# A change to a kernel

A Trainium2 kernel in raw Bass. Each change is traced through the code before it is run; then its result is given, and at the end why.

## The inputs

The reference program's inputs, by name, type and shape:

~~~text
x: float32 [1250, 512]
src: int32 [20000]
dst: int32 [20000]
edge_weight: float32 [20000]
node_vec1: float32 [1250, 1]
L0_gnn_W: float32 [512, 512]
L1_gnn_f_w1: float32 [64, 16]
L1_gnn_f_b1: float32 [16]
L1_gnn_f_w2: float32 [16, 16]
L1_gnn_f_b2: float32 [16]
L1_gnn_s1_w: float32 [4, 16, 512]
L1_gnn_s1_b: float32 [4, 512]
L1_gnn_b1_w: float32 [4, 16, 512]
L1_gnn_b1_b: float32 [4, 512]
L1_gnn_wq: float32 [4, 512, 512]
L1_gnn_bq: float32 [4, 512]
L1_gnn_wk: float32 [4, 512, 512]
L1_gnn_bk: float32 [4, 512]
L1_gnn_wv: float32 [4, 512, 512]
L1_gnn_bv: float32 [4, 512]
L1_gnn_wo: float32 [4, 512, 512]
L1_gnn_bo: float32 [4, 512]
L1_gnn_s2_w: float32 [4, 16, 512]
L1_gnn_s2_b: float32 [4, 512]
L1_gnn_b2_w: float32 [4, 16, 512]
L1_gnn_b2_b: float32 [4, 512]
L1_gnn_m_w1: float32 [4, 512, 512]
L1_gnn_m_b1: float32 [4, 512]
L1_gnn_m_w2: float32 [4, 512, 512]
L1_gnn_m_b2: float32 [4, 512]
L2_gnn_eps: float32 [1]
L2_gnn_W1: float32 [512, 512]
L2_gnn_b1: float32 [512]
L2_gnn_gamma1: float32 [512]
L2_gnn_beta1: float32 [512]
L2_gnn_W2: float32 [512, 512]
L2_gnn_b2: float32 [512]
L2_gnn_gamma2: float32 [512]
L2_gnn_beta2: float32 [512]
L3_gnn_Ws: float32 [8, 512, 64]
L3_gnn_Wb: float32 [8, 64]
L3_gnn_a_w: float32 [8, 128]
L3_gnn_a_b: float32 [8]
~~~

## The kernel

This version passes the check below. Parts that the changes do not touch are left out, as marked.

~~~python
from contextlib import ExitStack
import numpy as np
import concourse.bass as bass
from concourse import mybir
ALU = mybir.AluOpType
ACT = mybir.ActivationFunctionType
AX = mybir.AxisListType
F32 = mybir.dt.float32
F32R = mybir.dt.float32r
BF16 = mybir.dt.bfloat16
F16 = mybir.dt.float16
I32 = mybir.dt.int32
NODES, DIM, EDGES = 1250, 512, 20000
TILE = 125
TILES = NODES // TILE
# ... lines 16 to 22 left out
CHUNKS = DIM // 128
# ... lines 24 to 27 left out
LAYERS1, HEADS1, HDIM1 = 4, 4, 128
# ... lines 29 to 32 left out
def packer(nc, start):
    at = [start]
    def place(name, shape, dtype):
        size = int(np.prod(shape[1:])) * (2 if dtype in (BF16, F16) else 4)
        t = nc.alloc_sbuf_tensor_at(name, shape, dtype, offset=SBUF_BASE + at[0])
        at[0] += -(-size // 32) * 32
        return t
    return place
def edge_layer(nc, fx, psum, src, dst, weight, count_rows, x, log_rows, w0, noise, f_w1, f_b1, f_w2, f_b2, bq, bk, b1):
    with ExitStack() as ctx:
        def sem(name):
            return ctx.enter_context(nc.semaphore(name))
# ... lines 45 to 57 left out
        kept = packer(nc, CONDS_AT + 5024)("counts_by_target_rows", [128, 2, NODES], F32)
# ... lines 59 to 69 left out
        place = packer(nc, VALUES_AT + 5248)
# ... lines 71 to 73 left out
        w_sb = [place(f"first_weight_{c}", [128, DIM], F32) for c in range(2)]
# ... lines 75 to 81 left out
        w_sb.append(place("first_weight_2", [128, DIM], F32))
        w_sb.append(packer(nc, CONDS_AT + 5024 + 10016)("first_weight_3", [128, DIM], F32))
        place = packer(nc, WORK_AT + TILES * DIM * 4)
        phase = place("noise_phase", [2 * FREQS, NODES], F32)
        turns = place("noise_turns", [2 * FREQS, NODES], F32)
        inner = packer(nc, WORK_AT + TILES * DIM * 4)("condition_inner", [COND, NODES], F32)
        absent = packer(nc, WORK_AT + TILES * DIM * 4 + 5024)("absent_counts", [128, TILES, 128], F32)
# ... lines 89 to 146 left out
        def _(sp):
# ... lines 148 to 156 left out
            sp.dma_start(phase[:, :], noise.rearrange("n a -> a n").broadcast_to([2 * FREQS, NODES])).then_inc(n_loaded, 16)
# ... lines 158 to 168 left out
            for q in range(GROUPS0):
                sp.wait_ge(unturn, 3 * q + 3)
                sp.dma_start(count_rows[q * 128:(q + 1) * 128, :], kept[:, q % 2, :]).then_inc(fx.counts_kept[q % 2], 16)
# ... lines 172 to 193 left out
        def _(dve):
# ... lines 195 to 293 left out
            def log_group(q):
# ... lines 295 to 299 left out
                dve.scalar_tensor_tensor(counts, counts, HDIM1 ** 0.5, absent[0:TILE], ALU.mult, ALU.add).then_inc(log_ready, 1)
            begin = load(dve, 0, 0)
            for b in range(BANDS):
                end, skew = load(dve, 1, b), load(dve, 2, b)
                with dve.Fori(begin, end) as n:
# ... lines 305 to 308 left out
                    for k in range(SETS):
                        dve.wait_ge(oh_free, n * SETS + (k + 1))
                        if k == 0:
                            v.tensor_tensor(plain, ids[0:TILE, b * BAND:(b + 1) * BAND].unsqueeze(1).broadcast_to([TILE, SETS, BAND]),
                                            cols[0:TILE, 1, bass.ds(t, SETS)].unsqueeze(2).broadcast_to([TILE, SETS, BAND]),
# ... lines 314 to 316 left out
                        if k == 0:
                            dve.wait_ge(band_half, n + 1)
                            v.tensor_tensor(
                                station[0:TILE, bass.ds(at, 1), :, 1:SPAN, :].rearrange("p a q k j -> p (a q) k j"),
                                plain.unsqueeze(2).broadcast_to([TILE, SETS, 3, BAND]),
                                parts[0:TILE, bass.ds(t, SETS), :].unsqueeze(3).broadcast_to([TILE, SETS, 3, BAND]),
# ... lines 323 to 453 left out
        def _(act):
            act.wait_ge(consts, 3)
            for k in range(SETS):
                nc.scalar.activation(kept[0:1, 0, k:k + 1], ones[0:1, 0:1], ACT.Copy).then_inc(oh_free, 1)
            act.wait_ge(ready, 1)
            def copy_unit(q, u):
# ... lines 460 to 463 left out
                nc.scalar.activation(kept[:, q % 2, 4 * u * TILE:4 * u * TILE + n], TURN_BANK[:, 0:n], ACT.Copy).then_inc(unturn, 1)
# ... lines 465 to 512 left out
SLOT_B_AT = SLOT_A_AT + 4 * 5024
VALUES_AT = SLOT_B_AT + 4 * 5024
WORK_AT = VALUES_AT + TILES * DIM * 4
WORK_SIZE = 33280
HEADW_AT = WORK_AT + WORK_SIZE
CONDS_AT = HEADW_AT + 8192
FIXED_AT = CONDS_AT + 5024 + 4096 + 4096 + 4096
LAST_AT = WORK_AT + TILES * DIM * 4 + 640
ROW_TAIL = 2 * CHUNKS * DIM * 4
PI = float(np.pi)
SPLIT_ROWS, LOW_ROWS = 48, 32
UNIT3 = HDIM1 ** 0.5
BEND3 = 0.8 * UNIT3
class LastWeights:
    def __init__(self, nc):
        place = packer(nc, WORK_AT + TILES * DIM * 4)
        self.bias_a = place("score_bias_row", [128, HEADS3], F32)
        place = packer(nc, LAST_AT)
        self.w_sb = place("projection_weights", [128, CHUNKS, DIM], F32)
        self.row_b = place("projection_bias_row", [128, DIM], F32)
        self.score_w = place("score_weights", [128, CHUNKS, SPLIT_ROWS], F32)
        self.score_b = place("score_biases", [128, SPLIT_ROWS], F32)
        self.score_rows = packer(nc, HEADW_AT + TILES * DIM * 4)("score_vector_rows", [128, 2, DIM], F32)
        self.logs = packer(nc, SLOT_A_AT)("logs_by_source", [128, TILES, NODES], F32)
        self.mask = packer(nc, HEADW_AT)("absent_edges_by_target", [128, TILES, NODES], BF16)
class Fixed:
    def __init__(self, nc):
        place = packer(nc, FIXED_AT)
        self.passed = nc.alloc_semaphore("waits_passed")
        self.counts_kept = [nc.alloc_semaphore(f"counts_kept_{k}") for k in range(2)]
        self.logs_kept = nc.alloc_semaphore("logs_kept")
        self.ident = place("identity", [128, 128], F32)
        self.ones = place("all_ones", [128, 128], F32)
        self.eps = place("norm_eps", [128, 1], F32)
        self.tiny = place("log_floor", [128, 1], F32)
        self.stats = place("norm_stats", [128, 2, 6], F32)
        self.moments = place("norm_moments", [128, 2, 2], F32)
        self.std = place("norm_std", [128, 2], F32)
        self.rstd = place("norm_rstd", [128, 2], F32)
        self.shift = place("norm_shift", [128, 2], F32)
        self.qkb = place("head_biases", [128, 3, LAYERS1 * HEADS1], F32)
        self.peak = place("row_peaks", [128, 2, 2], F32)
        self.mass = place("row_masses", [128, TILES, 3], F32)
        self.nodes = packer(nc, WORK_AT)("nodes", [128, TILES, DIM], F32)
        self.count_src = packer(nc, LOGS_AT)("counts", [128, TILES, WIDE], F32)
        self.count_dst = packer(nc, LOGS_AT)("counts_by_target", [128, TILES, WIDE], F32)
        self.before = packer(nc, HEADW_AT)("layer_input", [128, TILES, DIM], F32)
        self.weight_src = packer(nc, TURNED_AT)("weights", [128, TILES, WIDE], F32)
        self.cond = packer(nc, CONDS_AT)("condition_parts", [96, NODES], F32R)
        place = packer(nc, VALUES_AT + 2 * CHUNKS * DIM * 4 + 2944)
        self.factor = place("diagonal_factor", [128, 2], F32)
        self.diagonal = place("diagonal", [128, TILE], F32)
ROW_PARTS = ((0, 112), (112, TILE))
def wait_apart(eng, fx, sem, value):
    eng.wait_ge(sem, value)
    eng.sem_inc(fx.passed, 1)
def norm_stats(dve, fx, at, rows, own, own_value, var_ready):
    dve.bn_stats(fx.stats[0:TILE, at, :], rows).then_inc(own, 1)
    wait_apart(dve, fx, own, own_value)
    dve.bn_aggr(fx.moments[0:TILE, at, :], fx.stats[0:TILE, at, :]).then_inc(var_ready, 1)
def norm_std(nc, fx, at, std_ready):
    nc.scalar.activation(fx.std[0:TILE, at:at + 1], fx.moments[0:TILE, at, 1:2], ACT.Sqrt,
                         bias=fx.eps[0:TILE, :]).then_inc(std_ready, 1)
def norm_rows(dve, fx, at, out, rows, own, own_value):
    dve.reciprocal(fx.rstd[0:TILE, at:at + 1], fx.std[0:TILE, at:at + 1]).then_inc(own, 1)
    dve.wait_ge(own, own_value)
    return dve.tensor_scalar(out, rows, fx.moments[0:TILE, at, 0:1], fx.rstd[0:TILE, at:at + 1],
                             ALU.subtract, ALU.mult)
def three(pe, out, left, right, first, last):
    (lh, ll), (rh, rl) = left, right
    pe.matmul(out, lh, rh, start=first, stop=False, skip_group_check=True)
    pe.matmul(out, lh, rl, start=False, stop=False, skip_group_check=True)
    return pe.matmul(out, ll, rh, start=False, stop=last, skip_group_check=True)
def second_layer(nc, fx, psum, spill, count_rows, next_eps, wq, wk, wv, wo, m1, m2, bv, bo, b2, s1, sb1, t1, tb1, s2, sb2, t2, tb2):
    with ExitStack() as ctx:
        def sem(name):
            return ctx.enter_context(nc.semaphore(name))
        EARLY = 4
        place = packer(nc, TURNED_AT)
        y_h = place("turned_high", [128, CHUNKS, NODES], F32R)
        y_l = place("turned_low", [128, CHUNKS, NODES], F32R)
        slot_weights, slot_row, attended, other_first, queries, keys = [], [], [], [], [], []
        for q, at in (("a", SLOT_A_AT), ("b", SLOT_B_AT)):
            place = packer(nc, at)
            slot_weights.append([place(f"slot_{q}_{p}", [128, CHUNKS, DIM], F32R) for p in ("high", "low")])
            slot_row.append(place(f"slot_{q}_bias_row", [128, DIM], F32))
            place = packer(nc, at)
            attended.append(place(f"attended_turned_{q}", [128, HEADS1 - 1, NODES], F32))
            other_first.append([place(f"other_first_keys_{q}_{p}", [128, CUTS[0][1]], F32R) for p in ("high", "low")])
            place = packer(nc, at)
            queries.append([place(f"queries_{q}_{p}", [128, NODES], F32R) for p in ("high", "low")])
            keys.append([[place(f"keys_{q}_{k}_{p}", [128, z - a], F32R) for p in ("high", "low")] for k, (a, z) in enumerate(CUTS)])
# ... lines 605 to 610 stand in the diff
        vf = place("value_rows", [128, 2, DIM], F32)
        place = packer(nc, WORK_AT)
        prob = place("probabilities", [128, 2, NODES], F32)
        pt = place("turned_probability_parts", [128, 2, 2 * TILES, 128], BF16)
        place = packer(nc, WORK_AT + TILES * DIM * 4)
        parts = place("probability_parts", [128, 2, 2 * TILES, 128], BF16)
        other_last = [place(f"other_last_keys_{p}", [128, NODES - CUTS[2][0]], F32R) for p in ("high", "low")]
        early = packer(nc, HEADW_AT)("early_rows", [128, EARLY, DIM], F32)
        hw = packer(nc, HEADW_AT)("head_weights", [128, 2, 2, CHUNKS, HDIM1], F32R)
        place = packer(nc, CONDS_AT + 5024)
        sw = place("condition_weight_parts", [96, 2, DIM], F32R)
        raw = place("condition_weights", [32, 2, DIM], F32)
        stage = place("weight_stage", [128, 2, DIM], F32)
        pair_y = (y_h, y_l)
        def sem(name):
            return ctx.enter_context(nc.semaphore("L1_" + name))
        raw_loaded = sem("raw_loaded")
        conds_ready = sem("conds_ready")
        cond_own = sem("cond_own")
        stage_w0 = sem("stage_w0")
        stage_w1 = sem("stage_w1")
        split_high = sem("split_high")
        w_ready = sem("w_ready")
        bias_loaded = sem("bias_row_loaded")
        x_spilled = sem("x_spilled")
        x_early = sem("x_early")
        x_back = [sem(f"x_back_{k}") for k in range((TILES - EARLY) // 2)]
        mod_ready = sem("mod_ready")
        stats_own = sem("stats_own")
        var_ready = sem("var_ready")
        std_ready = sem("std_ready")
        finish_own = sem("finish_own")
        rstd_own = sem("rstd_own")
        y_ready = sem("y_ready")
        y_turned = sem("y_turned")
        y_high = sem("y_high")
        y_low = sem("y_low")
        v_prod = sem("v_prod")
        v_copied = sem("v_copied")
        v_sum = sem("v_sum")
        v_high = sem("v_high")
        v_low = sem("v_low")
        proj_prod = sem("proj_prod")
        proj_high = sem("proj_high")
        proj_low = sem("proj_low")
        qk_done = sem("qk_done")
        scored = sem("scored")
        peaked = sem("peaked")
        exped = sem("exped")
        inverted = sem("inverted")
        parts_clear = sem("probability_parts_clear")
        part_high = sem("probability_high")
        part_low = sem("probability_low")
        high_turned = [sem(f"high_turned_{k}") for k in range(2)]
        low_turned = [sem(f"low_turned_{k}") for k in range(2)]
        pv_done = sem("pv_done")
        o_done = sem("o_done")
        att_high = sem("att_high")
        att_low = sem("att_low")
        o_prod = sem("o_prod")
        x_biased = sem("x_biased")
        residual = sem("residual")
        h_prod = sem("h_prod")
        h_rows = sem("h_rows")
        h_high = sem("h_high")
        h_low = sem("h_low")
        m_prod = sem("m_prod")
        x_done = sem("x_done")
        x2_biased = sem("x2_biased")
        counts_loaded = sem("counts_loaded")
        eps_loaded = sem("next_eps_loaded")
        diagonal_own = sem("diagonal_step")
        stage_loaded = [stage_w0, stage_w1]
        GROUPS = TILES // 2
        FIRST_PROJECTIONS = ((0, 0), (1, 0), (0, 1), (1, 1), (1, 2), (0, 2))
        PROJECTIONS = ((1, 0), (0, 0), (1, 2), (0, 1), (1, 1), (0, 2))
        NEXT_AT = {3: 0, 5: 1, 6: 2, 8: 3, 9: 4}
        CUT_TILES = (5, 9, TILES)
        STEPS, LAG, DRAIN = TILES * HEADS1, 3, 2
        AFTER = TILES + 2
        HIDDEN_AT = {5: (0,), 6: (1,), 7: (2,), 8: (3,), 9: (4,), 10: (5,), 11: (6, 7), 12: (8,), 13: (9,)}
# ... lines 692 to 697 stand in the diff
            return (b + 1) % 2
        def attended_slot(b):
            return b % 2
        def output_bank(t):
            return bank(3 + t) if t < 3 else bank(3 if t % 2 else 7)
        def cols(t):
            return slice(t * TILE, (t + 1) * TILE)
        def norm_at(bp, s):
            if bp >= 0 and 0 <= s < TILES:
                return bp, 1, s
            if bp < LAYERS1 - 1 and 0 <= s - AFTER < TILES:
                return bp + 1, 0, s - AFTER
            return None
        def steps_of(bp, more):
            return range(DRAIN if bp >= 0 else AFTER, AFTER + TILES + (more if bp < LAYERS1 - 1 else 0))
        def kept_rows(t):
            return early[0:TILE, t, :] if t < EARLY else fx.nodes[0:TILE, t, :]
        def score_bank(h, i):
            return 3 * ((h + i) % 2)
        def projection_bank(h, c):
            if h == 0:
                return (3, 7)[c % 2]
            return score_bank(h, 1) if c == 4 else 7
        def projection_of(h, c):
            return (FIRST_PROJECTIONS if h == 0 else PROJECTIONS)[c]
        def keys_of(b, h, cut):
            if h % 2 == 1 and cut != 1:
                return other_first[attended_slot(b)] if cut == 0 else other_last
            return keys[scored_slot(b)][cut]
        def projected(b, h, c, part):
            w, cut = projection_of(h, c)
            return queries[scored_slot(b)][part][:, CUTS[cut][0]:CUTS[cut][1]] if w == 0 else keys_of(b, h, cut)[part][:, :]
        def projection_at(h, i):
            if i == 0 and h > 0:
                return h, 5
            return (h + 1, NEXT_AT[i]) if h < HEADS1 - 1 and i in NEXT_AT else None
        def weighted_bank(h, i):
            return 6 + i % 2 if h == HEADS1 - 1 else 6
        def by_tile(rows):
            return rows.rearrange("p (d n) -> p d n", n=TILE)
        def row_scores(dve, scores, i, T, scale):
            p = fx.peak[0:TILE, T % 2]
            dve.tensor_tensor_reduce(prob[0:TILE, T % 2, :], scores, fx.count_src[0:TILE, i, 0:NODES], scale, MASKED,
                                     ALU.add, ALU.max, p[:, 0:1]).then_inc(scored, 1)
            dve.wait_ge(scored, T + 1)
            dve.tensor_scalar(p[:, 1:2], p[:, 0:1], MASKED * 1e-5, -1.0, ALU.max, ALU.mult).then_inc(peaked, 1)
        def row_mass(dve, i, T):
            m = fx.mass[0:TILE, i]
            dve.wait_ge(exped, T + 1)
            dve.tensor_scalar(m[:, 1:2], m[:, 0:1], 1e-30, None, ALU.max).then_inc(inverted, 1)
            dve.wait_ge(inverted, 2 * T + 1)
            dve.reciprocal(m[:, 2:3], m[:, 1:2]).then_inc(inverted, 1)
        block = ctx.enter_context(nc.Block())
        @block.sync
        def _(sp):
            def weight(b, i, src):
                sp.wait_ge(w_ready, 24 * b + i + 1)
                sp.dma_start(stage[:, i % 2, :] if len(src.shape) == 2 else
                             stage[:, i % 2, :].rearrange("p (c n) -> p c n", c=CHUNKS), src).then_inc(stage_loaded[i % 2], 16)
            def rows_of(w, b, c):
                return w[b:b + 1, c * 128:(c + 1) * 128, :].rearrange("a p n -> (a p) n")
            def head_of(w, b, h):
                return w[b:b + 1, :, h * HDIM1:(h + 1) * HDIM1].rearrange("a (c p) n -> p (a c) n", p=128)
            def condition(b, mats, ph):
                if b > 0 or ph == 1:
                    sp.wait_ge(conds_ready, 2 * b + ph)
                for k, (w, bias) in enumerate(mats):
                    sp.dma_start(raw[0:COND, k, :], w[b:b + 1].rearrange("a c n -> (a c) n")).then_inc(raw_loaded, 16)
                    sp.dma_start(raw[COND:COND + 1, k, :], bias[b:b + 1, :]).then_inc(raw_loaded, 16)
            def bias_row(out, v, b, n):
# ... lines 768 to 773 stand in the diff
                    sp.wait_ge(scored, 40 * LAYERS1)
                    sp.wait_ge(fx.logs_kept, 32)
                by_tile = count_rows[0:NODES, :].rearrange("(t p) s -> p t s", p=TILE)
                for a, z in ROW_PARTS:
                    sp.dma_start(fx.count_dst[a:z, t0:t1_, 0:NODES], by_tile[a:z, t0:t1_]).then_inc(counts_loaded, 16)
            def block_inputs(b):
                condition(b, ((s1, sb1), (t1, tb1)), 0)
                for i in (0, 1):
                    weight(b, i, rows_of(wv, b, i))
                if b > 0:
                    sp.wait_ge(x2_biased, 10 * b)
                bias_row(slot_row[attended_slot(b)], bv, b, 3 * b)
                for i in (2, 3):
                    weight(b, i, rows_of(wv, b, i))
                for i in range(4):
                    weight(b, 4 + i, head_of((wk, wq)[i % 2], b, i // 2))
                for t0, t1_ in SPILLS:
                    sp.wait_ge(x_done, 10 * b + t1_)
                    for a, z in ROW_PARTS:
                        sp.dma_start(spill[b].rearrange("(t p) d -> p t d", p=TILE)[a:z, t0:t1_], fx.nodes[a:z, t0:t1_]).then_inc(x_spilled, 16)
            sp.wait_ge(w_ready, 2)
            for k in range(2):
                sp.wait_ge(fx.counts_kept[k], 8 * GROUPS0)
            block_inputs(0)
            for b in range(LAYERS1):
                kept = spill[b].rearrange("(t p) d -> p t d", p=TILE)
                for h in range(HEADS1):
                    for i in range(TILES):
                        T = 40 * b + 10 * h + i
                        sp.wait_ge(part_high, T + 1)
                        if T >= 2:
                            sp.wait_ge(pv_done, T - 1)
                        sp.dma_start_transpose(pt[:, T % 2, 0:TILES], parts[:, T % 2, 0:TILES].rearrange("p d n -> p (d n)")).then_inc(high_turned[T % 2], 16)
                        sp.wait_ge(part_low, T + 1)
                        sp.dma_start_transpose(pt[:, T % 2, TILES:], parts[:, T % 2, TILES:].rearrange("p d n -> p (d n)")).then_inc(low_turned[T % 2], 16)
                        if h < HEADS1 - 2 and i in (5, 8):
                            k = 8 + 2 * h + (i == 8)
                            weight(b, k, head_of((wk, wq)[k % 2], b, h + 2))
                        if h == HEADS1 - 2 and i in (5, 8):
# ... lines 813 to 830 stand in the diff
                for k, t in enumerate(range(EARLY, TILES, 2)):
                    for a, z in ROW_PARTS:
                        sp.dma_start(fx.nodes[a:z, t:t + 2], kept[a:z, t:t + 2]).then_inc(x_back[k], 16)
                if b == LAYERS1 - 1:
                    sp.dma_start(fx.factor[:, 0:1], next_eps.rearrange("(a b) -> a b", a=1).broadcast_to([128, 1])).then_inc(eps_loaded, 16)
                    target_counts(0)
                for i in (2, 3):
                    weight(b, 16 + i, rows_of(m1, b, i))
                for i in (0, 1):
                    weight(b, 20 + i, rows_of(m2, b, i))
                if b == LAYERS1 - 1:
                    target_counts(1)
                    target_counts(2)
                for i in (2, 3):
                    weight(b, 20 + i, rows_of(m2, b, i))
                if b < LAYERS1 - 1:
                    block_inputs(b + 1)
            sp.wait_ge(mod_ready, 20 * LAYERS1)
            sp.wait_ge(conds_ready, 2 * LAYERS1)
            first = spill[0].rearrange("(t p) d -> p t d", p=TILE)
            for k, (t0, t1_) in enumerate(SPILLS):
                for a, z in ROW_PARTS:
                    sp.dma_start(fx.before[a:z, t0:t1_], first[a:z, t0:t1_]).then_inc(x_back[k], 16)
            for k in range(len(SPILLS)):
                sp.wait_ge(x_back[k], 32 * LAYERS1 + 32)
            sp.wait_ge(counts_loaded, 32 * len(COUNT_PIECES))
        @block.gpsimd
        def _(pool):
            def split(b, i, high, low):
                st = stage[:, i % 2, :]
                wait_apart(pool, fx, stage_loaded[i % 2], 16 * (12 * b + i // 2 + 1))
                if len(high.shape) == 3:
                    st = st.rearrange("p (c n) -> p c n", c=CHUNKS)
                nc.gpsimd.tensor_copy(high, st).then_inc(split_high, 1)
                pool.wait_ge(split_high, 24 * b + i + 1)
                nc.gpsimd.tensor_tensor(low, st, high.bitcast(F32), ALU.subtract).then_inc(w_ready, 1)
            def condition(b, ph):
                if ph == 1:
                    wait_apart(pool, fx, raw_loaded, 64 * (2 * b + ph + 1))
                    nc.gpsimd.tensor_copy(sw[64:96], raw[:, :, :]).then_inc(cond_own, 1)
                    wait_apart(pool, fx, cond_own, 4 * b + 2 * ph + 1)
                    nc.gpsimd.tensor_copy(sw[0:32], raw[:, :, :]).then_inc(cond_own, 1)
                pool.wait_ge(cond_own, 4 * b + 2 * ph + 2)
                nc.gpsimd.tensor_tensor(sw[32:64], raw[:, :, :], sw[0:32].bitcast(F32), ALU.subtract).then_inc(conds_ready, 1)
                pool.wait_ge(conds_ready, 2 * b + ph + 1)
            for k in range(2):
                pool.wait_ge(fx.counts_kept[k], 8 * GROUPS0)
            pool.memset(raw[:, :, :], 0.0).then_inc(w_ready, 1)
            pool.wait_ge(w_ready, 1)
# ... lines 880 to 913 stand in the diff
                    for i in range(4):
                        split(b, 20 + i, second[0][:, i, :], second[1][:, i, :])
                    for t in range(7, TILES):
                        with_second_bias(t)
                b = bp + 1
                if b < LAYERS1:
                    value_weights = slot_weights[attended_slot(b)]
                    if b > 0:
                        pool.wait_ge(x2_biased, 10 * b)
                    condition(b, 0)
                    if b > 0:
                        pool.wait_ge(h_prod, 10 * b)
                    for i in range(4):
                        split(b, i, value_weights[0][:, i, :], value_weights[1][:, i, :])
                    if b > 0:
                        pool.wait_ge(residual, 10 * b)
                    for i in (0, 1):
                        split(b, 4 + i, hw[:, 0, 1 - i], hw[:, 1, 1 - i])
                    pool.wait_ge(bias_loaded, 48 * b + 16)
                    for i in range(TILES + 1):
                        if i < TILES:
                            pool.wait_ge(v_copied, 10 * b + i + 1)
                            nc.gpsimd.tensor_tensor(vf[0:TILE, i % 2, :], vf[0:TILE, i % 2, :], slot_row[attended_slot(b)][0:TILE, :],
                                                    ALU.add).then_inc(v_sum, 1)
                        if i >= 1:
                            t = i - 1
                            pool.wait_ge(v_high, 10 * b + t + 1)
                            nc.gpsimd.tensor_tensor(v_l[0:TILE, t, :], vf[0:TILE, t % 2, :], v_h[0:TILE, t, :],
                                                    ALU.subtract).then_inc(v_low, 1)
            for b in range(LAYERS1):
                between(b - 1)
                pool.wait_ge(v_low, 10 * b + 10)
                if b == 0:
                    pool.memset(parts[96:128], 0.0).then_inc(parts_clear, 1)
                    pool.wait_ge(parts_clear, 1)
                pool.memset(parts[:, :, :, TILE:128], 0.0).then_inc(parts_clear, 1)
                pool.wait_ge(parts_clear, b + 2)
                for h in range(HEADS1 - 1):
                    if h == 1:
                        pool.wait_ge(mod_ready, 20 * b + 10)
                        pool.wait_ge(w_ready, 24 * b + 2 + 8)
                        condition(b, 1)
                    for k in range(2):
                        i = 6 + 2 * h + k
                        pool.wait_ge(proj_prod, 24 * b + 6 * h + (5 + k if h > 0 else 6))
                        split(b, i, hw[:, 0, 1 - k], hw[:, 1, 1 - k])
                high, low = slot_weights[attended_slot(b)]
# ... lines 961 to 966 stand in the diff
        @block.tensor
        def _(pe):
            def modulation(b, ph, t):
                L = 20 * b + 10 * ph + t
                pe.wait_ge(conds_ready, 2 * b + ph + 1)
                if L >= 1:
                    pe.wait_ge(y_ready, L)
                for k in range(2):
                    mm = pe.matmul(bank(k)[0:TILE], fx.cond[:, cols(t)], sw[:, k, :], start=True, stop=True)
                mm.then_inc(mod_ready, 1)
            def turn_rows(b, ph, t):
                L = 20 * b + 10 * ph + t
                pe.wait_ge(y_ready, L + 1)
                if ph == 1 and t == 1:
                    pe.wait_ge(o_done, 40 * b + 39)
                if L >= 2:
                    pe.wait_ge(y_low, L - 1)
                for c in range(CHUNKS):
                    mm = pe.transpose(bank(4 * (t % 2) + 2)[:, c * TILE:(c + 1) * TILE], yr[0:TILE, t % 2, c * 128:(c + 1) * 128],
                                      fx.ident[0:TILE, 0:TILE])
                mm.then_inc(y_turned, 1)
            def rows_product(t, out, weights, split=None, attended=None):
                for c in range(CHUNKS):
                    if split is not None:
                        pe.wait_ge(w_ready, split + c + 1)
                    if attended is not None:
                        pe.wait_ge(att_low, attended + c + 1 + (t if c == CHUNKS - 1 else 0))
                    mm = three(pe, out[0:TILE], [p[:, c, cols(t)] for p in pair_y], [p[:, c, :] for p in weights],
                               c == 0, c == CHUNKS - 1)
                return mm
            def hidden_half(b, k):
                n, half = k // 2, k % 2
                if k == 0:
                    pe.wait_ge(w_ready, 24 * b + 20 + 2)
                if half == 0:
                    pe.wait_ge(y_low, 20 * b + 10 + 2 * n + 2)
                if n >= 1:
                    pe.wait_ge(h_rows, 20 * b + 4 * n - 2 + 2 * half)
                for j in (2 * half, 2 * half + 1):
                    for c in range(CHUNKS):
                        mm = three(pe, bank(4 + half)[:, 256 * (j % 2):256 * (j % 2) + 250],
                                   [p[:, c, j * 128:(j + 1) * 128] for p in slot_weights[scored_slot(b)]],
                                   [p[:, c, 250 * n:250 * n + 250] for p in pair_y], c == 0 and j % 2 == 0, c == CHUNKS - 1)
                mm.then_inc(h_prod, 1)
            def output_rows(b, t):
                if t == 0:
                    pe.wait_ge(scored, 40 * b + 39)
                elif t == 4:
                    pe.wait_ge(o_done, 40 * b + 40)
                elif t >= 3:
                    pe.wait_ge(residual, 10 * b + t - 1)
                rows_product(t, output_bank(t), slot_weights[attended_slot(b)], 24 * b + 12 + 2 if t == 0 else None, 13 * b).then_inc(o_prod, 1)
            def second_rows(b, t):
                pe.wait_ge(h_low, 5 * b + t // 2 + 1)
                if t == 0:
                    pe.wait_ge(w_ready, 24 * b + 24 + 2)
                pe.wait_ge(*((residual, 10 * b + 10) if t < 2 else (x_done, 10 * b + 10 + t - 1)))
                rows_product(t, bank(4 * (t % 2) + 3), slot_weights[attended_slot(b)]).then_inc(m_prod, 1)
            def value_rows(b, t):
                pe.wait_ge(y_low, 20 * b + t + 1)
                if t >= 2:
                    pe.wait_ge(v_copied, 10 * b + t - 1)
                elif b > 0:
                    pe.wait_ge(h_rows, 20 * b)
                rows_product(t, bank(4 + t % 2), slot_weights[attended_slot(b)], 24 * b + 2 if t == 0 else None).then_inc(v_prod, 1)
            def project(b, h, c):
                w, cut = projection_of(h, c)
                a, z = CUTS[cut]
                if h == 0:
                    if c == 0:
                        pe.wait_ge(w_ready, 24 * b + 6 + 2)
                    pe.wait_ge(y_low, 20 * b + CUT_TILES[cut])
                    pe.wait_ge(*((x_done, 10 * b + 9 + c) if c < 2 else (proj_low, 24 * b + c - 1)))
                else:
                    if c < 2:
                        pe.wait_ge(w_ready, 24 * b + 6 + 2 * h + 1 + c)
                    if c == 4:
                        pe.wait_ge(scored, 40 * b + 10 * h - 1)
                    else:
                        pe.wait_ge(proj_low, 24 * b + 6 * h + min(c, 4))
# ... lines 1047 to 1049 left out
                mm.then_inc(proj_prod, 1)
# ... lines 1051 to 1070 left out
            for b in range(LAYERS1):
                between(b - 1)
                def scores(h, i):
# ... lines 1074 to 1085 left out
                    mm.then_inc(qk_done, 1)
                def weighted(h, i):
# ... lines 1088 to 1090 left out
                    if h == HEADS1 - 1 and i > 0:
# ... lines 1092 to 1095 left out
                    for d in range(TILES):
                        mm = three(pe, bank(weighted_bank(h, i))[:, 0:TILE], [p[0:TILE, d, h * HDIM1:(h + 1) * HDIM1] for p in (v_h, v_l)],
                                   [pt[0:TILE, T % 2, k * TILES + d, 0:TILE] for k in range(2)], d == 0, d == TILES - 1)
                    mm.then_inc(pv_done, 1)
                pe.wait_ge(proj_low, 24 * b + 6)
                pe.wait_ge(v_copied, 10 * b + 10)
                for h in range(HEADS1):
# ... lines 1103 to 1110 left out
                weighted(HEADS1 - 1, TILES - 3)
                pe.wait_ge(scored, 40 * b + 40)
                between_step(b, 0)
                weighted(HEADS1 - 1, TILES - 2)
                between_step(b, 1)
                weighted(HEADS1 - 1, TILES - 1)
            between(LAYERS1 - 1)
        @block.scalar
        def _(act):
# ... lines 1120 to 1133 left out
            def projected_high(b, h, c):
                w, cut = projection_of(h, c)
                wait_apart(act, fx, proj_prod, 24 * b + 6 * h + c + 1)
                nc.scalar.activation(projected(b, h, c, 0), bank(projection_bank(h, c))[:, 0:CUTS[cut][1] - CUTS[cut][0]], ACT.Identity,
                                     bias=fx.qkb[:, w, HEADS1 * b + h:HEADS1 * b + h + 1]).then_inc(proj_high, 1)
# ... lines 1139 to 1182 left out
            for b in range(LAYERS1):
                between(b - 1)
                act.wait_ge(v_low, 10 * b + 10)
                act.wait_ge(x_spilled, 96 * b + 96)
                def attended_high(c):
                    act.wait_ge(proj_prod, 24 * b + 24)
                    act.wait_ge(o_done, 40 * b + 10 * c + 10)
                    nc.scalar.activation(y_h[:, c, :], attended[attended_slot(b)][:, c, :], ACT.Copy).then_inc(att_high, 1)
# ... lines 1191 to 1203 left out
                def attend(h, i):
                    T = 40 * b + 10 * h + i
                    act.wait_ge(pv_done, T + 1)
                    if h < HEADS1 - 1:
                        nc.scalar.activation(attended[attended_slot(b)][:, h, cols(i)], bank(weighted_bank(h, i))[:, 0:TILE], ACT.Copy).then_inc(o_done, 1)
# ... lines 1209 to 1211 left out
                for h in range(HEADS1):
                    more = h < HEADS1 - 1
                    for i in range(TILES):
# ... lines 1215 to 1227 left out
                        if not more and i < HEADS1 - 1:
                            attended_high(i)
                attend(HEADS1 - 1, TILES - 3)
                attend(HEADS1 - 1, TILES - 2)
                between_step(b, 0)
                attend(HEADS1 - 1, TILES - 1)
# ... lines 1234 to 1236 left out
        def _(dve):
# ... lines 1238 to 1265 left out
            def projected_low(b, h, c):
                w, cut = projection_of(h, c)
                dve.wait_ge(proj_high, 24 * b + 6 * h + c + 1)
                dve.scalar_tensor_tensor(projected(b, h, c, 1), bank(projection_bank(h, c))[:, 0:CUTS[cut][1] - CUTS[cut][0]],
                                         fx.qkb[:, w, HEADS1 * b + h:HEADS1 * b + h + 1], projected(b, h, c, 0).bitcast(F32),
                                         ALU.add, ALU.subtract).then_inc(proj_low, 1)
            def joined(t):
# ... lines 1273 to 1280 left out
                for k, (t0, _) in enumerate(SPILLS):
                    if t == t0:
                        dve.wait_ge(x_back[k], 32 * LAYERS1 + 32)
# ... lines 1284 to 1298 left out
            def between_step(bp, s):
                if norm_at(bp, s - 2):
                    finish(*norm_at(bp, s - 2))
                if bp >= 0 and s < TILES:
                    dve.wait_ge(o_prod, 10 * bp + s + 1)
                    dve.wait_ge(x_biased, 10 * bp + s + 1)
                    if s < EARLY:
                        dve.wait_ge(part_low, 40 * bp + 40)
                    dve.tensor_tensor(fx.nodes[0:TILE, s, :], output_bank(s)[0:TILE], kept_rows(s),
# ... lines 1308 to 1339 left out
            for b in range(LAYERS1):
                between(b - 1)
                dve.wait_ge(x_spilled, 96 * b + 96)
                dve.wait_ge(v_low, 10 * b + 10)
                def attended_low(c):
                    dve.wait_ge(att_high, 13 * b + c + 1)
                    dve.tensor_tensor(y_l[:, c, :], attended[attended_slot(b)][:, c, :], y_h[:, c, :].bitcast(F32),
                                      ALU.subtract).then_inc(att_low, 1)
                def last_attended_low(i):
                    T = 40 * b + 10 * (HEADS1 - 1) + i
                    dve.wait_ge(att_high, 13 * b + HEADS1 + i)
                    dve.tensor_tensor(y_l[:, HEADS1 - 1, cols(i)], bank(weighted_bank(HEADS1 - 1, i))[:, 0:TILE], y_h[:, HEADS1 - 1, cols(i)].bitcast(F32),
                                      ALU.subtract).then_inc(att_low, 1)
                    dve.wait_ge(att_low, 13 * b + HEADS1 + i)
# ... lines 1354 to 1362 left out
                for h in range(HEADS1):
                    more = h < HEADS1 - 1
                    for i in range(TILES):
# ... lines 1366 to 1373 left out
                        wait_apart(dve, fx, qk_done, T + 1)
# ... lines 1375 to 1377 left out
                        row_scores(dve, psum[0:TILE, at:at + NODES], i, T, HDIM1 ** -0.5)
# ... lines 1379 to 1382 left out
                        if not more and 1 <= i <= HEADS1 - 1:
# ... lines 1384 to 1395 left out
def third_layer(nc, fx, lw, psum, count_rows, log_rows, w1, b1, g1, be1, w2, b2, g2, be2, ws, wb, a_w, a_b):
    with ExitStack() as ctx:
        def sem(name):
            return ctx.enter_context(nc.semaphore("L2_" + name))
# ... lines 1400 to 1402 left out
        place = packer(nc, VALUES_AT)
        w = [place(f"batch_weight_{k}", [128, CHUNKS, DIM], F32) for k in range(2)]
# ... lines 1405 to 1408 left out
        weighted = place("score_vector_products", [128, DIM], F32)
# ... lines 1410 to 1422 left out
        def _(sp):
# ... lines 1424 to 1431 left out
            sp.dma_start(lw.row_b[:, :], wb.rearrange("(a h) d -> a (h d)", a=1).broadcast_to([128, DIM])).then_inc(last_loaded, 16)
            sp.dma_start(lw.bias_a[:, :], a_b.rearrange("(a h) -> a h", a=1).broadcast_to([128, HEADS3])).then_inc(last_loaded, 16)
            for k in range(2):
                sp.dma_start(lw.score_rows[:, k, :].rearrange("p (h d) -> p h d", h=HEADS3),
                             a_w[:, k * HDIM3:(k + 1) * HDIM3].unsqueeze(0).broadcast_to([128, HEADS3, HDIM3])).then_inc(last_loaded, 16)
            early, by_tile = TILES - 2, log_rows.rearrange("(t p) s -> p t s", p=TILE)
            for a, z in ROW_PARTS:
                sp.dma_start(lw.logs[a:z, 0:early, :], by_tile[a:z, 0:early, :]).then_inc(logs_loaded, 16)
# ... lines 1440 to 1445 left out
            for a, z in ROW_PARTS:
                sp.dma_start(lw.logs[a:z, early:, :], by_tile[a:z, early:, :]).then_inc(logs_loaded, 16)
# ... lines 1448 to 1562 left out
def fourth_layer(nc, fx, lw, psum, out):
    with ExitStack() as ctx:
        def sem(name):
            return ctx.enter_context(nc.semaphore("L3_" + name))
# ... lines 1567 to 1643 left out
        def _(dve):
            high, low = fx.ident[0:SPLIT_ROWS, 0:WAYS], fx.ident[0:SPLIT_ROWS, LOW_ROWS:SPLIT_ROWS]
            dve.tensor_tensor(fold[:, :], high, low, ALU.add).then_inc(picked, 1)
            dve.tensor_copy(row_pick[:, :, :], fx.ident[0:TILES, 0:TILES].unsqueeze(2).broadcast_to([TILES, TILES, 128])).then_inc(picked, 1)
            dve.wait_ge(picked, 2)
            dve.tensor_copy(pick[:, :, :], fold[:, :].bitcast(F32).unsqueeze(2).broadcast_to([SPLIT_ROWS, WAYS, 128])).then_inc(picked, 1)
# ... lines 1650 to 1686 left out
            def out_part(h, k):
# ... lines 1688 to 1696 left out
                dve.tensor_tensor(part[0:TILE, k], view[:, :, 0:HDIM3], v.unsqueeze(2).broadcast_to([TILE, HALF, HDIM3]),
# ... lines 1698 to 1891 left out
def graph_network(nc, t, out):
# ... lines 1893 to 1895 left out
    spill = nc.dram_tensor("block_inputs_kept", [LAYERS1, NODES, DIM], F32, kind="Internal").ap()
    count_rows = nc.dram_tensor("counts_kept", [WIDE, NODES], F32, kind="Internal").ap()
    log_rows = nc.dram_tensor("logs_kept", [NODES, NODES], F32, kind="Internal").ap()
# ... lines 1899 to 1904 left out
    second_layer(nc, fx, psum, spill, count_rows, l2("eps"), l1("wq"), l1("wk"), l1("wv"), l1("wo"), l1("m_w1"), l1("m_w2"), l1("bv"), l1("bo"),
# ... lines 1906 to 1909 left out
def kernel(**inputs):
# ... lines 1911 to 1920 left out
    out = nc.dram_tensor("out_nodes", (NODES, DIM), _mybir.dt.float32, kind="ExternalOutput").ap()
# ... lines 1922 to 1924 left out
~~~

## The check

Each version is built for the chip and then run in the instruction-level simulator with its race detector on. The run must end, and the outputs must be finite and agree with the reference within bounds. A version can fail by a data race, a semaphore race, a deadlock, NaN or inf, wrong values, a read of memory that it has not written, or a refusal by the build. The simulator fills memory that was never written with NaN and refuses most reads of bytes that still belong to an earlier tile.

## Change 1, to the kernel above

~~~diff
--- before.py
+++ after.py
@@ -605,6 +605,7 @@
         place = packer(nc, VALUES_AT)
         v_h = place("values_high", [128, TILES, DIM], BF16)
         v_l = place("values_low", [128, TILES, DIM], BF16)
+        out_bias = packer(nc, VALUES_AT + TILES * DIM * 2)("output_bias_row", [128, HEADS1, 2 * HDIM1], F32)
         hidden = packer(nc, VALUES_AT)("hidden_rows", [128, 2, CHUNKS, 250], F32)
         place = packer(nc, WORK_AT + TILES * DIM * 4)
         yr = place("conditioned_rows", [128, 2, DIM], F32)
@@ -692,6 +693,7 @@
         PROJECT_AT = {AFTER + TILES: (0,), AFTER + TILES + 1: (1,), AFTER + TILES + 2: (2,), AFTER + TILES + 3: (3, 4, 5)}
         SPILLS = ((0, 4), (4, 8), (8, TILES))
         COUNT_PIECES = ((0, 2), (2, 6), (6, TILES))
+        EARLY_AT = {1: 0, 2: 1, 6: 2, 7: 3}
         def bank(n):
             return psum[:, n * BANK:(n + 1) * BANK]
         def scored_slot(b):
@@ -768,6 +770,9 @@
                 if n > 0:
                     sp.wait_ge(bias_loaded, 16 * n)
                 sp.dma_start(out[:, :], v[b:b + 1, :].broadcast_to([128, DIM])).then_inc(bias_loaded, 16)
+            def output_bias(b):
+                sp.wait_ge(bias_loaded, 16 * (3 * b + 1))
+                sp.dma_start(out_bias[:, :, 0:HDIM1], bo[b:b + 1, :].broadcast_to([128, DIM]).rearrange("p (c n) -> p c n", c=HEADS1)).then_inc(bias_loaded, 16)
             def target_counts(k):
                 t0, t1_ = COUNT_PIECES[k]
                 if k == 0:
@@ -813,18 +818,20 @@
                             weight(b, 12 + (i == 8), rows_of(wo, b, int(i == 8)))
                         if h == HEADS1 - 1 and i in (3, 5):
                             weight(b, 14 + (i == 5), rows_of(wo, b, 2 + (i == 5)))
-                        if h == HEADS1 - 1 and i == 7:
+                        if h == HEADS1 - 1 and i == 8:
                             weight(b, 16, rows_of(m1, b, 0))
-                        if h == HEADS1 - 1 and i == 8:
-                            sp.wait_ge(qk_done, 40 * b + 40)
-                            bias_row(slot_row[attended_slot(b)], bo, b, 3 * b + 1)
+                        if h == HEADS1 - 1 and i == 4:
+                            sp.wait_ge(pv_done, 40 * b + 10 * (HEADS1 - 1))
+                            output_bias(b)
                         if h == 0 and i == 2:
                             condition(b, ((s2, sb2), (t2, tb2)), 1)
-                        if h == HEADS1 - 1 and i == 3:
-                            sp.wait_ge(proj_prod, 24 * b + 24)
-                            sp.wait_ge(x_spilled, 96 * b + 96)
+                        if h == HEADS1 - 1 and i in EARLY_AT:
+                            t = EARLY_AT[i]
+                            if t == 0:
+                                sp.wait_ge(proj_prod, 24 * b + 24)
+                                sp.wait_ge(x_spilled, 96 * b + 96)
                             for a, z in ROW_PARTS:
-                                sp.dma_start(early[a:z], kept[a:z, 0:EARLY]).then_inc(x_early, 16)
+                                sp.dma_start(early[a:z, t:t + 1], kept[a:z, t:t + 1]).then_inc(x_early, 16)
                 weight(b, 17, rows_of(m1, b, 1))
                 bias_row(slot_row[scored_slot(b)], b2, b, 3 * b + 2)
                 sp.wait_ge(pv_done, 40 * b + 40)
@@ -880,34 +887,33 @@
             pool.affine_select(out=raw[:, 0, :], in_=raw[:, 0, :], compare_op=ALU.not_equal, fill=1.0,
                                base=-(COND + 1), pattern=[[0, DIM]], channel_multiplier=1).then_inc(w_ready, 1)
             pool.wait_ge(w_ready, 2)
+            def with_output_bias(b, t):
+                if t == 0:
+                    pool.wait_ge(bias_loaded, 48 * b + 32)
+                if t < EARLY:
+                    pool.wait_ge(x_early, 128 * b + 32 * (t + 1))
+                if t >= EARLY and t % 2 == 0:
+                    pool.wait_ge(x_back[(t - EARLY) // 2], 32 * b + 32)
+                kept = kept_rows(t).rearrange("p (c n) -> p c n", c=HEADS1)
+                nc.gpsimd.tensor_tensor(kept, kept, out_bias[0:TILE, :, 0:HDIM1], ALU.add).then_inc(x_biased, 1)
             def between(bp):
                 b = bp
                 if b >= 0:
                     first, second = slot_weights[scored_slot(b)], slot_weights[attended_slot(b)]
-                    def with_output_bias(t):
-                        if t == 0:
-                            pool.wait_ge(bias_loaded, 48 * b + 32)
-                            pool.wait_ge(x_early, 32 * b + 32)
-                        if t >= EARLY and t % 2 == 0:
-                            pool.wait_ge(x_back[(t - EARLY) // 2], 32 * b + 32)
-                        kept = kept_rows(t)
-                        nc.gpsimd.tensor_tensor(kept, kept, slot_row[attended_slot(b)][0:TILE, :], ALU.add).then_inc(x_biased, 1)
                     def with_second_bias(t):
                         if t == 0:
                             pool.wait_ge(bias_loaded, 48 * b + 48)
                         pool.wait_ge(y_ready, 20 * b + 10 + t + 1)
                         nc.gpsimd.tensor_tensor(fx.nodes[0:TILE, t, :], fx.nodes[0:TILE, t, :], slot_row[scored_slot(b)][0:TILE, :],
                                                 ALU.add).then_inc(x2_biased, 1)
-                    for t in range(EARLY):
-                        with_output_bias(t)
                     for i in range(2):
                         split(b, 16 + i, first[0][:, i, :], first[1][:, i, :])
                     for t in range(EARLY, 6):
-                        with_output_bias(t)
+                        with_output_bias(b, t)
                     for i in range(2, 4):
                         split(b, 16 + i, first[0][:, i, :], first[1][:, i, :])
                     for t in range(6, TILES):
-                        with_output_bias(t)
+                        with_output_bias(b, t)
                     for t in range(7):
                         with_second_bias(t)
                     pool.wait_ge(o_prod, 10 * b + 10)
@@ -961,6 +967,8 @@
                 pool.wait_ge(att_low, 13 * b + HEADS1 - 1)
                 for i in range(12, 16):
                     if i == 15:
+                        for t in range(EARLY):
+                            with_output_bias(b, t)
                         pool.wait_ge(qk_done, 40 * b + 40)
                     split(b, i, high[:, i - 12, :], low[:, i - 12, :])
             between(LAYERS1 - 1)
~~~

### Trace

1. The diff in order.
   - New name `out_bias`, [128, 4, 256] F32, at `VALUES_AT + TILES * DIM * 2`.
   - `EARLY_AT = {1: 0, 2: 1, 6: 2, 7: 3}`, which maps a step i to a row tile.
   - `output_bias(b)` on SP: a wait on `bias_loaded`, then a DMA of `bo` into columns 0:128 of each 256-wide group.
   - `weight(b, 16)` moves from i = 7 to i = 8. The bias load moves to i = 4 behind `pv_done`. The `early` load becomes eight DMAs per block, spread over i = 1, 2, 6, 7, all on `x_early`.
   - Pool: `with_output_bias(b, t)` moves out of `between`, waits on `x_early` per tile and reads `out_bias`.
   - The Pool calls for t = 0..3 move in front of `split(b, 15)`.

2. Placement of `out_bias`. `v_h` takes 10 * 512 * 2 = 10240 bytes from `VALUES_AT`, and `v_l` takes bytes 10240 to 20480. `out_bias` is 4 * 256 * 4 = 4096 bytes, 10240 to 14336, so it lies on tiles 0..3 of `v_l`. `hidden` ends at 2 * 4 * 250 * 4 = 8000, and `fx.factor` starts at 16384 + 2944 = 19328. Only `v_l` is shared.

3. Does the bias load destroy values that PE still reads? Group c covers bytes 1024c to 1024c + 512 of `v_l`, which are the first 256 BF16 columns of tile c, heads 0 and 1. `weighted(3, i)` reads `h * HDIM1` onward, bytes 768 to 1024 of each tile. The DMA follows `sp.wait_ge(pv_done, 40 * b + 10 * (HEADS1 - 1))`, so heads 0 to 2 are finished. The bytes of head 3 are not written. The overlay is sound.

4. The next write of these bytes is `v_l` for block b + 1, by Pool itself, after all its bias additions and after waits such as `v_copied` and `v_high`. The tile's partition split is the same per core. Closed.

5. `bias_loaded` by hand, b = 0: `bv` brings 16. `output_bias` waits for 16 * 1 and brings 32. `bias_row(..., b2, b, 2)` waits for 32 and brings 48. For b = 3 the values are 160, 176, 192. Pool waits at 48b + 32 before tile 0. Each DMA starts only after the previous total, so each value names one DMA. The destination is complete on partitions 0:125 before `out_bias[0:TILE, :, 0:HDIM1]` reads it. The Pool operands are SBUF F32 of shape [125, 4, 128] on all three sides, which suits GpSimd.

6. Can the moved steps lock up? At b = 0, Pool does splits 12, 13, 14, then tiles 0..3, then waits `qk_done` 40, then split 15. Weight 15 is issued at i = 5 behind `w_ready` 16, which is the two initial increments plus splits 0..13. Weight 16 at i = 8 waits for `w_ready` 17, which split 14 gives. Weight 17 waits for 18, which is split 15; all `early` DMAs were issued by i = 7. The bias is issued at i = 4, where SP has already waited for `pv_done` 33 against the 30 that it needs. No cycle shows in the printed lines.

7. Is `early` free at i = 1? It shares `HEADW_AT` with `hw`. Tile 0 is issued only after `sp.wait_ge(proj_prod, 24 * b + 24)`, the last projection of the block, and after `x_spilled` 96b + 96. Later tiles follow on the same SP program, so both waits still cover them. By i = 1 SP has waited for `pv_done` 40b + 30, and the fifth projection of head 3 sits at its i = 0. This is free of a lock as well.

8. `x_early` by hand, b = 0. At i = 1 SP issues two DMAs, rows 0:112 and 112:125 of tile 0, each adding 16. At i = 2 it issues two for tile 1. At i = 6 and 7 come four more. The total is 128. Pool waits for 32, 64, 96, 128; at b = 3 for 416, 448, 480, 512. The totals agree, so the last wait is met only by all eight.

9. What does the wait for 32 prove? Between tile 0's DMAs and tile 1's, SP executes the waits of step i = 2: `part_high`, `pv_done`, `part_low`. None waits on `x_early`, and those semaphores come from the probability and product chain, which does not read `early`. So the four DMAs of tiles 0 and 1 can be in flight together on one semaphore.

10. Could the queue's order make 32 mean tile 0? The Trainium skill's page on DMA bandwidth and descriptors states that completion is not FIFO per issuing engine. Two DMAs in flight sharing one semaphore can satisfy a wait by the later one's engine completions. The split into 112 and 13 rows also gives different engine counts: 16 for 112 rows and 13 for 13 rows, with three increments of the latter posted at once. Thus 32 can be made from tile 1's increments while part of tile 0 is missing.

11. Does another Pool wait close it? Before tile 0 Pool has passed `att_low`, `stage_loaded` for weight 14, issued at i = 3, and `bias_loaded` 48b + 32, from a DMA issued at i = 4. These are other DMAs, on other semaphores; their completion does not settle which increments the wait for 32 on `x_early` counts. Pool can reach the wait after all four early DMAs were issued. The same holds for 96 against tiles 2 and 3, issued at i = 6 and i = 7 with only unrelated waits between.

12. The old text had a single total, `x_early` 32b + 32, met by both DMAs only. Elsewhere partial progress has separate semaphores, `x_back[k]` and `stage_loaded[i % 2]`, or a wait between loads as in `bias_row`. The new `x_early` has neither.

13. The consequence is twofold. The waits at 32, 64 and 96 can be met by different sets of increments, and the Pool read and write of `early[0:TILE, 2, :]` is then not ordered with its load. The ambiguous wait is present in the program on every schedule, in block 0 already; stale data needs an unlucky one. The remaining changes (overlay, bias count, stage order) hold. The forecast is that the run is stopped by a semaphore race on `x_early`, with a data race on the `early` rows as the alternative report.

Verdict before the run: it fails with a semaphore race (chance of passing: 10 in 100).

### Result

The version failed with a semaphore race.

~~~text
SemaphoreRace: Pool (I-12619) waits for semaphore $150 L1_x_early >= 32, which can be met by SP (I-11489) (incremented it to 32) and also by SP (I-11496) (incremented it to 64): on hardware the wait may pass after either.
~~~

## Trying a fix

Steps 9 and 10 found this fault. Pool's `L1_x_early >= 32` wants tile 0, but SP's increments to 32 and to 64 share that semaphore with nothing ordering them. Each early tile needs its own semaphore, counted per block; this keeps all four loads free to overlap.

~~~diff
--- before.py
+++ after.py
@@ -635,5 +635,5 @@
         bias_loaded = sem("bias_row_loaded")
         x_spilled = sem("x_spilled")
-        x_early = sem("x_early")
+        x_early = [sem(f"x_early_{t}") for t in range(EARLY)]
         x_back = [sem(f"x_back_{k}") for k in range((TILES - EARLY) // 2)]
         mod_ready = sem("mod_ready")
@@ -832,5 +832,5 @@
                                 sp.wait_ge(x_spilled, 96 * b + 96)
                             for a, z in ROW_PARTS:
-                                sp.dma_start(early[a:z, t:t + 1], kept[a:z, t:t + 1]).then_inc(x_early, 16)
+                                sp.dma_start(early[a:z, t:t + 1], kept[a:z, t:t + 1]).then_inc(x_early[t], 16)
                 weight(b, 17, rows_of(m1, b, 1))
                 bias_row(slot_row[scored_slot(b)], b2, b, 3 * b + 2)
@@ -892,5 +892,5 @@
                     pool.wait_ge(bias_loaded, 48 * b + 32)
                 if t < EARLY:
-                    pool.wait_ge(x_early, 128 * b + 32 * (t + 1))
+                    pool.wait_ge(x_early[t], 32 * b + 32)
                 if t >= EARLY and t % 2 == 0:
                     pool.wait_ge(x_back[(t - EARLY) // 2], 32 * b + 32)
~~~

Each semaphore now receives exactly two increments of 16 per block, so 32b + 32 needs both row parts of its own tile. The next block's loads of that tile follow Pool's wait through the weight and projection chain. Three more semaphores are allocated; number 150 plus the printed names after it stays well below 256. A hazard in the `out_bias` overlay or in a left-out use of `x_early` could still show, but the printed waits cover the overlay. Chance of passing: 86 in 100.

The patched version passed the check.

The run confirms that one semaphore per early tile satisfies the simulator and its race detector, with the `out_bias` overlay and the moved steps kept; the patched version was not run on a chip. The patch cures the fault: it adds no wait to SP and gives up no overlap, only three more semaphores. The three hunks need each other.

## Why change 1 failed

An increment that a wait does not count is safe if it is ordered after the wait, or after the increments that the wait does count; tile 1's are neither. That the chip needs this rests on the Trainium skill's page on DMA bandwidth and descriptors, which lets DMAs in flight fill each other's count. Before the change the block's one wait took the full total. By that page a chip could let Pool add the bias to rows of `early` that have not landed (not run).

The trace in hindsight. The forecast was right, by the reported cause. Steps 9 and 10 decided it, and both hold.

Step 2 is false in "Only `v_l` is shared": `batch_weight_1` in the third layer covers bytes 8192 to 16384 from `VALUES_AT`, so it holds 10240 to 14336 too. Step 4 is false for block 3 in "The next write of these bytes is `v_l` for block b + 1": no block follows it, and the third layer's weights take those bytes. Step 7 is false in "the fifth projection of head 3 sits at its i = 0": `return h, 5` is c = 5, the sixth.

The pass of the patched version, which keeps the `out_bias` overlay, the moved weight 16 and the Pool order, settles those doubts for the simulator only. Step 13's data race was offered only as an alternative report; the patch orders those rows as well.

To carry over. When one load is cut into several that are waited for in steps, check whether each later piece is issued only after the earlier wait has passed, or only after the increments which that wait counts have all arrived; if it is neither, intermediate totals on one shared DMA semaphore do not identify a piece.
